# A change to a kernel

A Trainium2 kernel in raw Bass. Each change is traced through the code before it is run; then its result is given, and at the end why.

## The inputs

From the reference program:

~~~python
kernel_name = 'mk_conv_attn_hybrid_d2_conv_nchw96_f8f633'
~~~

The reference program's inputs, by name, type and shape:

~~~text
x: float32 [8, 96, 64, 64]
L0_conv_ln1_g: float32 [96]
L0_conv_ln1_b: float32 [96]
L0_conv_skip_scale: float32 [96]
L0_conv_ln2_g: float32 [96]
L0_conv_ln2_b: float32 [96]
L0_conv_skip_scale2: float32 [96]
L0_conv_in_proj_w: float32 [384, 96]
L0_conv_conv2d_w: float32 [192, 1, 3, 3]
L0_conv_conv2d_b: float32 [192]
L0_conv_x_proj_w: float32 [4, 38, 192]
L0_conv_dt_projs_w: float32 [4, 192, 6]
L0_conv_dt_projs_b: float32 [4, 192]
L0_conv_A_logs: float32 [768, 16]
L0_conv_Ds: float32 [768]
L0_conv_out_norm_g: float32 [192]
L0_conv_out_norm_b: float32 [192]
L0_conv_out_proj_w: float32 [96, 192]
L0_conv_cab_w1: float32 [32, 96, 3, 3]
L0_conv_cab_b1: float32 [32]
L0_conv_cab_w2: float32 [96, 32, 3, 3]
L0_conv_cab_b2: float32 [96]
L0_conv_ca_w1: float32 [3, 96, 1, 1]
L0_conv_ca_b1: float32 [3]
L0_conv_ca_w2: float32 [96, 3, 1, 1]
L0_conv_ca_b2: float32 [96]
L1_attn_Wqkv: float32 [96, 288]
L1_attn_bqkv: float32 [288]
L1_attn_Wff: float32 [96, 96]
L1_attn_bff: float32 [96]
L1_ffn_W1: float32 [384, 96]
L1_ffn_b1: float32 [384]
L1_ffn_W2: float32 [96, 384]
L1_ffn_b2: float32 [96]
~~~

## The kernel

This version passes the check below. Parts that the changes do not touch are left out, as marked.

~~~python
import concourse.bass as bass
import numpy as np
from concourse import mybir
from contextlib import ExitStack
F32 = mybir.dt.float32
BF16 = mybir.dt.bfloat16
F16 = mybir.dt.float16
F8 = mybir.dt.float8e5
ALU = mybir.AluOpType
ACT = mybir.ActivationFunctionType
AX_X = mybir.AxisListType.X
NB, C, H, W = 8, 96, 64, 64
L = H * W
DI = 2 * C
DA = 128
DR = DI - DA
NS = 16
RANK = 6
XR3 = 3 * (RANK + 2 * NS)
NDIR = 4
GROUPS = 32
HEADS = 6
HD = C // HEADS
HID = 4 * C
MT = HID // 128
SQ3 = 3
EPS = 1e-5
CH = 512
NCH = L // CH
RPC = CH // W
SC = 1024
NSC = L // SC
PAD = W + 2
CRR = 16
CRC = CRR * W
CONVR = H // CRR
SLOTS = 2
CREDIT = 4
RING = 6
CRING = 4
BRING = 2
LAG = 4
POOLED = (2, 5, 7, 10, 13, 15)
NP = len(POOLED)
PRE_AT = 2
DT_AT = (7, 9, 11)
Y_AT = 4
LN_EXP_SET = 6
def column_map():
    at, cols = 0, {}
    for name, shape in (
        ("conv_b", (2,)), ("conv_wr", (9,)), ("dt_b", (6,)), ("ln1", (2,)), ("on", (2, 2)),
        ("w_out", (2, C)), ("skip", (1,)), ("ln2", (2,)), ("cab1_b", (1,)), ("cab2_b", (1,)), ("skip2", (1,)), ("ca1", (SQ3,)), ("ca1_b", (1,)),
        ("ca2", (C,)), ("ca2_b", (1,)), ("wq_t", (C + 1,)), ("w_kv", (2 * C,)), ("w_ff", (C,)),
        ("bff_row", (C,)), ("b1", (MT,)), ("b2", (1,)),
        ("ident", (128,)), ("ones_c", (C,)), ("ones_di", (128,)), ("block3", (C,)), ("groups", (GROUPS,)),
        ("minus_ab", (2,)), ("heads", (C,)), ("shifts", (C,)), ("eps", (1,)), ("one", (1,)),
    ):
        cols[name] = (at, shape)
        at += int(np.prod(shape))
    return cols, at
def phase_columns():
    at, cols = 0, {}
    for name, shape in (("w_in", (512,)), ("w_x3", (NDIR, 3, XR3)), ("cab1", (3, C)), ("cab2", (3, C))):
        cols[name] = (at, shape)
        at += int(np.prod(shape))
    return cols, at
def setup_columns():
    at, cols = 0, {}
    for name, shape in (("conv_w", (9,)), ("a_log", (6, NS)), ("ds", (2, NDIR)), ("dt_w", (8, 128)), ("sel", (2, NS)), ("w1_t", (HID,)), ("w2_t", (MT, C))):
        cols[name] = (at, shape)
        at += int(np.prod(shape))
    return cols, at
def build(nc, x, weights, phase_weights, setup_weights, out, gate_dram, gn_dram):
    bc_dram = nc.dram_tensor("bc", (NDIR, 2, NS, L), F32, kind="Internal").ap()
    cols, n_cols = column_map()
    pcols, n_pcols = phase_columns()
    x3_col, post_col = pcols["w_x3"][0], pcols["cab1"][0]
    scols, n_scols = setup_columns()
    place = [(nc.sbuf_base + 31) // 32 * 32]
    def put(name, shape, dt):
        size = int(np.prod(shape[1:])) * (4 if dt == F32 else 2 if dt in (BF16, F16) else 1)
        t = nc.alloc_sbuf_tensor_at(name, shape, dt, offset=place[0])
        place[0] += (size + 31) // 32 * 32
        return t
    wt = put("wt", [128, n_cols], F32)
    conv_diag = put("conv_diag", [128, 9, 128], F32)
    sel = put("sel", [XR3, NS, 2 * 128], BF16)
    dt_w = put("dt_w", [XR3, 3, 8, 128], BF16)
    a_neg = put("a_neg", [128, 6, NS], F32)
    d_sum = put("d_sum", [128, 2], F32)
    w1_q = put("w1_q", [C, HID], F8)
    w2_q = put("w2_q", [128, MT, C], F8)
    b1_q8 = put("b1_q8", [128, MT], F8)
    b2_q8 = put("b2_q8", [C, 1], F8)
    b1_q = put("b1_q", [128, MT], F32)
    b2_q = put("b2_q", [C, 1], F32)
    carry = put("carry", [128, NS], F32)
    base = place[0]
    def at(name, shape, dt, offset):
        return nc.alloc_sbuf_tensor_at(name, shape, dt, offset=base + offset)
    KB16 = L * 4
    B0 = 6 * KB16
    PADB = (PAD * PAD * 4 + 31) // 32 * 32
    B1, B2, C0 = B0 + PADB, B0 + 2 * PADB, B0 + 3 * PADB
    def big(name, slot, parts=128):
        return at(name, [parts, L], F32, slot)
    def col(name, p=128, i=None):
        first, shape = cols[name]
        ap = wt[0:p, first:first + int(np.prod(shape))]
        if len(shape) == 2:
            ap = ap.rearrange("p (a b) -> p a b", a=shape[0])
        if len(shape) == 3:
            ap = ap.rearrange("p (a b c) -> p a b c", a=shape[0], b=shape[1])
        return ap if i is None else ap[:, i:i + 1]
    def phase_col(t, name, p=128):
        first, shape = pcols[name]
        first -= post_col if first >= post_col else x3_col if first >= x3_col else 0
        ap = t[0:p, first:first + int(np.prod(shape))]
        if len(shape) == 2:
            ap = ap.rearrange("p (a b) -> p a b", a=shape[0])
        if len(shape) == 3:
            ap = ap.rearrange("p (a b c) -> p a b c", a=shape[0], b=shape[1])
        return ap
    def scol(t, name, p=128):
        first, shape = scols[name]
        ap = t[0:p, first:first + int(np.prod(shape))]
        return ap.rearrange("p (a b) -> p a b", a=shape[0]) if len(shape) == 2 else ap
    x_tok = at("x_tok", [128, GROUPS, C], F32, B2 + 1536)
    x_nat = big("x_nat", C0 + 512, C)
    w_in_sb = at("w_in_sb", [128, x3_col], F32, KB16)
    gn_t = big("gn_t", 2 * KB16, C)
    cen1 = big("cen1", 3 * KB16, C)
    sq1 = big("sq1", 0, C)
    rs1 = big("rs1", 5 * KB16, C)
    pad = [at(f"pad{i}", [128, PAD, PAD], F32, o) for i, o in enumerate((B0, B1))]
    gate_a = big("gate_a", B2)
    gate_r = big("gate_r", 4 * KB16, DR)
    gn_small = at("gn_small", [C, 64], F32, C0)
    w_x3_sb = at("w_x3_sb", [128, post_col - x3_col], F32, C0 + 512)
    ua = big("ua", 0)
    ur = big("ur", KB16)
    parts = at("parts", [XR3, NDIR, L], BF16, 2 * KB16)
    conv_acc = big("conv_acc", 5 * KB16)
    hi = at("hi", [XR3, L], BF16, 4 * KB16)
    mid = at("mid", [XR3, L], BF16, 4 * KB16 + KB16 // 2)
    rests = [big(f"rest{i}", o, XR3) for i, o in enumerate((5 * KB16, B0))]
    ya = big("ya", 4 * KB16)
    yr = big("yr", 5 * KB16)
    KB4 = SC * 4
    scan_place = iter(range(B0, B0 + 64 * KB4, KB4))
    def scan_buf(name, ring=None):
        first = [next(scan_place) for _ in range(ring or 1)][0]
        return at(name, [128, SC] if ring is None else [128, ring, SC], F32, first)
    delta, du, relu_v, log_z, zexp = map(scan_buf, ("delta", "du", "relu_v", "log_z", "zexp"))
    decay, state, c_sb, b_sb, dbu = (scan_buf(n, r) for n, r in (("decay", 2), ("state", RING), ("c_sb", CRING),
                                                                 ("b_sb", BRING), ("dbu", BRING)))
    yrc = big("yrc", 0, DR)
    sqa = big("sqa", KB16)
# ... lines 160 to 194 left out
    with ExitStack() as ctx:
        ps2 = [ctx.enter_context(nc.psum_tensor(f"ps{i}", [128, SC], F32)) for i in range(4)]
# ... lines 197 to 201 left out
        conv_mm u_ready conv_r ur_ready xp_mm xp_hi xp_rest xp_mid xp_ready bc_stored_0 bc_stored_1
        pre_mm dt_abs dt_relu dt_exp dt_one dt_ln dt_low dt_high delta_sum delta_ready du_ready
        b_mm decayed dbu_ready dbu_pooled scanned carried weighted summed y_taken
        c_in_0 c_in_1 c_in_2 c_in_3 b_in_0 b_in_1
        back_in yr_mm yr_copied on_mean_mm on_centered on_squared on_var_mm on_log on_rsqrt on_unit on_affine
# ... lines 207 to 213 left out
        S = {n: ctx.enter_context(nc.semaphore(n)) for n in names}
# ... lines 215 to 224 left out
            def _(sp):
                sp.dma_start(wt[:, :], weights).then_inc(S["w_loaded"], 16)
                sp.dma_start(setup[:, :], setup_weights).then_inc(S["w_loaded"], 16)
                load_x(sp, 0, S["w_loaded"], S["w_loaded"])
                sp.wait_ge(S["w_loaded"], 48 + 16 * GROUPS)
            @block.scalar
            def _(act):
                act.wait_ge(S["w_loaded"], 48 + 16 * GROUPS)
                nc.scalar.activation(a_neg[:, :, :], scol(setup, "a_log"), ACT.Exp).then_inc(S["setup_act"], 1)
            @block.vector
            def _(dve):
                dve.wait_ge(S["w_loaded"], 48 + 16 * GROUPS)
                for t in range(9):
                    nc.vector.tensor_scalar(conv_diag[:, t, :], col("ident"), scol(setup, "conv_w")[:, t:t + 1],
                                            None, ALU.mult)
                for half in range(2):
                    nc.vector.tensor_copy(sel[:, :, half * 128:half * 128 + 128],
                                          scol(setup, "sel", XR3)[:, half, :].unsqueeze(2).broadcast_to([XR3, NS, 128]))
                src = scol(setup, "dt_w", XR3)
                nc.vector.tensor_copy(dt_w[:, 0, :, :], src).then_inc(S["setup_dve"], 1)
                dve.wait_ge(S["setup_dve"], 1)
                nc.vector.tensor_tensor(dt_r[:, :, :], src, dt_w[:, 0, :, :], ALU.subtract).then_inc(S["setup_dve"], 1)
                dve.wait_ge(S["setup_dve"], 2)
                nc.vector.tensor_copy(dt_w[:, 1, :, :], dt_r[:, :, :]).then_inc(S["setup_dve"], 1)
                dve.wait_ge(S["setup_dve"], 3)
                nc.vector.tensor_tensor(dt_w[:, 2, :, :], dt_r[:, :, :], dt_w[:, 1, :, :], ALU.subtract)
                nc.vector.tensor_reduce(d_sum[:, :], scol(setup, "ds"), AX_X, ALU.add)
                nc.vector.tensor_copy(w1_q[:, :], scol(setup, "w1_t", C), saturate=False)
                nc.vector.tensor_copy(w2_q[:, :, :], scol(setup, "w2_t"), saturate=False)
                nc.vector.tensor_copy(b1_q8[:, :], col("b1"), saturate=False).then_inc(S["setup_dve"], 1)
                nc.vector.tensor_copy(b2_q8[:, :], col("b2", C), saturate=False).then_inc(S["setup_dve"], 1)
                dve.wait_ge(S["setup_dve"], 5)
                nc.vector.tensor_copy(b1_q[:, :], b1_q8[:, :])
                nc.vector.tensor_copy(b2_q[:, :], b2_q8[:, :])
                dve.wait_ge(S["setup_act"], 1)
                nc.vector.tensor_scalar(a_neg[:, :, :], a_neg[:, :, :], -1.0, None, ALU.mult)
# ... lines 261 to 263 left out
        def sl(j):
            return slice(j * CH, (j + 1) * CH) if isinstance(j, int) else bass.ds(j * CH, CH)
        def rows(j, by=0):
            return slice(j * RPC + by, j * RPC + by + RPC) if isinstance(j, int) else bass.ds(j * RPC + by, RPC)
        def rc(ap):
            return ap.rearrange("p (r w) -> p r w", w=W)
# ... lines 270 to 287 left out
        def ln_root(act, j, bank, var_mm, root, logged, done, p=C):
# ... lines 289 to 295 left out
        def prep_a(img):
            bank = dict(zip(("turn0", "turn1", "mean", "za", "var", "zr", "xi", "xr"), sum(ps, [])))
            with nc.Block() as block:
                @block.sync
                def _(sp):
                    sp.dma_start(w_in_sb[:, :], phase_weights[:, 0:x3_col]).then_inc(S["w_in_loaded"], 16)
                    sp.wait_ge(S["gn_ready"], NCH)
                    sp.dma_start(gn_dram, gn_t[:, :]).then_inc(S["gn_stored"], 16)
                @block.gpsimd
                def _(pool):
                    for i in range(2):
                        pool.memset(pad[i][:, :, :], 0.0).then_inc(S["pads_zero"], 1)
                @block.scalar
                def _(act):
                    ln_exp_tables(act)
                    act.wait_ge(S["gn_mm"], 1)
                    act.activation(gn_small[:, 0:32], bank["xr"][0:C, 32:64], ACT.Ln,
                                   bias=col("eps", C)).then_inc(S["gn_act"], 1)
                    act.wait_ge(S["gn_act"], 1)
                    act.activation(gn_small[:, 0:32], gn_small[:, 0:32], ACT.Exp, scale=-0.5)\
                       .then_inc(S["gn_act"], 1)
                    def affine(j):
                        act.wait_ge(S["ln1_unit"], j + 1)
                        act.activation(cen1[:, sl(j)], cen1[:, sl(j)], ACT.Identity, bias=col("ln1", C, 1),
                                       scale=col("ln1", C, 0)).then_inc(S["ln1_ready"], 1)
                    def z_out(j):
                        act.wait_ge(S["za_mm"], j + 1)
                        act.copy(gate_a[:, sl(j)], bank["za"]).then_inc(S["za_out"], 1)
                        act.wait_ge(S["zr_mm"], j + 1)
                        act.copy(gate_r[:, sl(j)], bank["zr"][0:DR, :]).then_inc(S["zr_out"], 1)
                    staggered((1, lambda j: ln_square(act, j, cen1, S["ln1_centered"], sq1, S["ln1_squared"])),
                              (2, lambda j: ln_root(act, j, bank["var"], S["ln1_var_mm"], rs1, S["ln1_log"],
                                                    S["ln1_rsqrt"])),
                              (3, affine), (4, z_out))
# ... lines 330 to 372 left out
                def _(pe):
                    pe.wait_ge(S["gn_dve"], 1)
                    pe.matmul(bank["xi"][0:C, 0:1], col("block3", C), rs1[:, 64:65], start=True, stop=True)\
                      .then_inc(S["mean_mm"], 1)
                    pe.wait_ge(S["gn_dve"], 5)
                    pe.matmul(bank["xr"][0:C, 0:32], rs1[:, 128:224], col("groups", C), start=True, stop=True)
                    pe.matmul(bank["xr"][0:C, 32:64], rs1[:, 256:352], col("groups", C), start=True, stop=True)\
                      .then_inc(S["gn_mm"], 1)
                    pe.wait_ge(S["scales_ready"], 1)
                    pe.wait_ge(S["w_in_loaded"], 16)
                    w_in = phase_col(w_in_sb, "w_in", C)
                    def turn(j):
                        wait_free(pe, S["gn_scaled"], j, 2)
                        for q in range(4):
                            mm = pe.transpose(bank[f"turn{j % 2}"][0:C, q * 128:(q + 1) * 128], x_tok[:, 4 * j + q, :],
                                              col("ident"))
                        mm.then_inc(S["x_turned"], 1)
                    def in_proj(j):
                        pe.wait_ge(S["ln1_ready"], j + 1)
                        for name, lo, hi_ in (("xi", 0, 128), ("xr", 128, 256), ("za", 256, 384), ("zr", 384, 512)):
                            wait_free(pe, S[name + "_out"], j)
                            pe.matmul(bank[name], w_in[:, lo:hi_], cen1[:, sl(j)], start=True, stop=True)\
                              .then_inc(S[name + "_mm"], 1)
                    staggered((0, turn),
                              (1, lambda j: ln_sum(pe, j, gn_t, S["gn_ready"], bank["mean"], S["ln1_centered"],
                                                   S["ln1_mean_mm"])),
                              (2, lambda j: ln_sum(pe, j, sq1, S["ln1_squared"], bank["var"], S["ln1_log"],
                                                   S["ln1_var_mm"])),
                              (4, in_proj))
# ... lines 402 to 404 left out
                def _(sp):
                    sp.dma_start(w_x3_sb[:, :], phase_weights[:, x3_col:post_col]).then_inc(S["w_x3_loaded"], 16)
                    sp.wait_ge(S["gates_ready"], NCH)
                    sp.dma_start(gate_dram[0:DA, :], gate_a[:, :]).then_inc(S["gates_stored"], 16)
                    sp.dma_start(gate_dram[DA:DI, :], gate_r[:, :]).then_inc(S["gates_stored"], 16)
                    for k in range(NDIR):
                        sp.wait_ge(S["xp_rest"], (k + 1) * NCH + SLOTS)
                        for h in range(2):
                            sp.dma_start(bc_dram[k, h], rests[k % 2][3 * NS * h:3 * NS * h + NS, :])\
                              .then_inc(S[f"bc_stored_{k % 2}"], 16)
                    sp.wait_ge(S["gates_stored"], 32)
                    sp.wait_ge(S["gn_stored"], 16)
                    sp.wait_ge(S["bc_stored_0"], 64)
                    sp.wait_ge(S["bc_stored_1"], 64)
                @block.tensor
                def _(pe):
                    with pe.Fori(0, NCH // SLOTS) as pair_of:
                        for s in range(SLOTS):
                            j = pair_of * SLOTS + s
                            pe.wait_ge(S["u_ready"], j + 1)
                            for t in range(9):
                                mm = pe.matmul(ps[0][s], conv_diag[:, t, :],
                                               pad[0][:, rows(j, t // 3), t % 3:t % 3 + W],
                                               start=(t == 0), stop=(t == 8))
                            mm.then_inc(S["conv_mm"], 1)
                    pe.wait_ge(S["u_ready"], NCH + SLOTS)
                    pe.wait_ge(S["ur_ready"], CONVR)
                    pe.wait_ge(S["w_x3_loaded"], 16)
                    for k in range(NDIR):
                        with pe.Fori(0, NCH // SLOTS) as pair_of:
                            for s in range(SLOTS):
                                j = pair_of * SLOTS + s
                                by_col = ua[:, :].rearrange("p (h w) -> p w h", w=W)[:, rows(j), :]
                                pe.wait_ge(S["xp_rest"], k * NCH + j + 1)
                                o = ps[2][s][0:XR3, :]
                                pe.matmul(o, phase_col(w_x3_sb, "w_x3")[:, k, 0, :], ua[:, sl(j)], start=True, stop=False)
                                pe.matmul(rc(o), phase_col(w_x3_sb, "w_x3")[:, k, 1, :], by_col, start=False, stop=False)
                                pe.matmul(o, phase_col(w_x3_sb, "w_x3")[:, k, 2, :], ur[:, sl(j)],
                                          start=False, stop=True).then_inc(S["xp_mm"], 1)
                @block.scalar
                def _(act):
                    act.sem_inc(S["u_ready"], SLOTS)
                    with act.Fori(0, NCH // SLOTS) as pair_of:
                        for s in range(SLOTS):
                            j = pair_of * SLOTS + s
                            act.wait_ge(S["conv_mm"], j + 1)
                            act.activation(ua[:, sl(j)], ps[0][s], ACT.Silu, bias=col("conv_b", 128, 0))\
                               .then_inc(S["u_ready"], 1)
                            act.activation(gate_a[:, sl(j)], gate_a[:, sl(j)], ACT.Silu)
                            act.activation(gate_r[:, sl(j)], gate_r[:, sl(j)], ACT.Silu)\
                               .then_inc(S["gates_ready"], 1)
                        act.wait_ge(S["conv_r"], 9 * pair_of + 9)
                        part = bass.ds(pair_of * CRC, CRC)
                        act.activation(ur[0:DR, part], conv_acc[0:DR, part], ACT.Silu,
                                       bias=col("conv_b", 128, 1)[0:DR, :])
                        turned = ur[DR:128, :].rearrange("p (w h) -> p h w", h=H)[:, bass.ds(pair_of * CRR, CRR), :]
                        act.activation(turned, rc(conv_acc[DR:128, part]), ACT.Silu,
                                       bias=col("conv_b", 128, 1)[DR:128, :]).then_inc(S["ur_ready"], 1)
                    act.wait_ge(S["gates_stored"], 32)
                    act.wait_ge(S["gn_stored"], 16)
                    for k in range(NDIR):
                        with act.Fori(0, NCH // SLOTS) as pair_of:
                            for s in range(SLOTS):
                                j = pair_of * SLOTS + s
                                act.wait_ge(S["xp_mm"], k * NCH + j + 1)
                                act.copy(hi[:, sl(j)], ps[2][s][0:XR3, :]).then_inc(S["xp_hi"], 1)
                                act.wait_ge(S["xp_rest"], k * NCH + j + 1 + SLOTS)
                                act.copy(mid[:, sl(j)], rests[k % 2][:, sl(j)]).then_inc(S["xp_mid"], 1)
                @block.vector
                def _(dve):
                    with dve.Fori(0, CONVR) as j:
                        acc = rc(conv_acc[:, bass.ds(j * CRC, CRC)])
                        for t in range(9):
                            tap = pad[1][:, bass.ds(j * CRR + t // 3, CRR), t % 3:t % 3 + W]
                            weight = col("conv_wr")[:, t:t + 1]
                            if t == 0:
                                dve.tensor_scalar(acc, tap, weight, None, ALU.mult).then_inc(S["conv_r"], 1)
                            else:
                                dve.wait_ge(S["conv_r"], 9 * j + t)
                                dve.scalar_tensor_tensor(acc, tap, weight, acc, ALU.mult, ALU.add)\
                                   .then_inc(S["conv_r"], 1)
                    dve.sem_inc(S["xp_rest"], SLOTS)
                    for k in range(NDIR):
                        rest = rests[k % 2]
                        if k >= 2:
                            dve.wait_ge(S[f"bc_stored_{k % 2}"], 32)
                        with dve.Fori(0, NCH // SLOTS) as pair_of:
                            for s in range(SLOTS):
                                j = pair_of * SLOTS + s
                                dve.wait_ge(S["xp_hi"], k * NCH + j + 1)
                                dve.scalar_tensor_tensor(rest[:, sl(j)], hi[:, sl(j)], col("minus_ab", XR3, 0),
                                                         ps[2][s][0:XR3, :], ALU.mult, ALU.add)\
                                   .then_inc(S["xp_rest"], 1)
                                dve.wait_ge(S["xp_mid"], k * NCH + j + 1)
                                dve.scalar_tensor_tensor(parts[:, k, sl(j)], mid[:, sl(j)], col("minus_ab", XR3, 1),
                                                         rest[:, sl(j)], ALU.mult, ALU.add).then_inc(S["xp_ready"], 1)
        def scan():
            pb, pc, py = ps2[0:2], ps2[2], ps2[3]
            def chunk_at(eng, T, c):
                if isinstance(c, int):
                    return c if T < 3 else NSC - 1 - c
                return eng.snap(c if T < 3 else c * -1 + (NSC - 1))
            def span(first, n):
                return slice(first, first + n) if isinstance(first, int) else bass.ds(first, n)
            def chunk(t, T, at):
                if T % 3 == 1:
                    return t[:, :].rearrange("p (h w) -> p w h", w=W)[:, span(at * (SC // H), SC // H), :]
                return t[:, span(at * SC, SC)]
            def like(t, T):
                return t.rearrange("p (w h) -> p w h", h=H) if T % 3 == 1 else t
            def part_cols(at, k, q):
                return parts[:, k, span(at * SC + q * CH, CH)]
            def each_chunk(body, eng):
                for T in range(6):
                    body(T, 0, (T - 1, NSC - 1) if T > 0 else None, (T, 1))
                    with eng.Fori(1, NSC - 1) as c:
                        body(T, c, (T, c - 1), (T, c + 1))
                    body(T, NSC - 1, (T, NSC - 2), (T + 1, 0) if T < 5 else None)
            def c_landed(T, c, n):
                before = sum(32 if t % 3 == 2 else 16 for t in range(T)) * (NSC * NS // CRING)
                return (c * (NS // CRING) + (n // CRING + 1)) * (32 if T % 3 == 2 else 16) + before
            def b_landed(T, c, i):
                before = sum(32 if t % 3 == 2 else 16 for t in range(T)) * (NSC * NP // BRING)
                return (c * (NP // BRING) + (i // BRING + 1)) * (32 if T % 3 == 2 else 16) + before
            with nc.Block() as block:
                @block.sync
                def _(sp):
                    def spread_row(T, at, kind, n, dst, landed):
                        if T % 3 < 2:
                            sp.dma_start(dst, bc_dram[2 * (T // 3) + kind, T % 3, n:n + 1, span(at * SC, SC)]
                                         .broadcast_to([128, SC])).then_inc(S[landed], 16)
                        else:
                            for h in range(2):
                                sp.dma_start(dst[DR * h:DR * h + DR, :],
                                             bc_dram[2 * (T // 3) + kind, h, n:n + 1, span(at * SC, SC)]
                                             .broadcast_to([DR, SC])).then_inc(S[landed], 16)
                    def steps(T, c, previous, following):
                        g = c + T * NSC
                        at = chunk_at(sp, T, c)
                        for n in range(NS):
                            if n in POOLED:
                                i = POOLED.index(n)
                                sp.wait_ge(S["dbu_pooled"], g * NP + i - BRING + 1 + CREDIT)
                                spread_row(T, at, 0, n, b_sb[:, i % BRING, :], f"b_in_{i % BRING}")
                            sp.wait_ge(S["weighted"], g * NS + n - CRING + 1 + CREDIT)
                            spread_row(T, at, 1, n, c_sb[:, n % CRING, :], f"c_in_{n % CRING}")
                    each_chunk(steps, sp)
                @block.tensor
                def _(pe):
                    pe.sem_inc(S["summed"], CREDIT)
                    def spread(T, at, bank, n):
                        first = (0, 128, 64)[T % 3]
                        for q in range(2):
                            mm = pe.matmul(bank[:, q * CH:(q + 1) * CH], sel[:, n, first:first + 128],
                                           part_cols(at, 2 * (T // 3), q), start=True, stop=True)
                        return mm
                    def pre_dt(T, at):
                        ways = [(2 * (T // 3) + T % 3,) * 2] if T % 3 < 2 else \
                            [(2 * (T // 3) + h, 4 + 2 * (T // 3) + h) for h in range(2)]
                        for q in range(2):
                            for i, (k, w) in enumerate(ways):
                                for p in range(3):
                                    mm = pe.matmul(pc[:, q * CH:(q + 1) * CH], dt_w[:, p, w, :],
                                                   part_cols(at, k, q), start=(i == 0 and p == 0),
                                                   stop=(i == len(ways) - 1 and p == 2))
                        mm.then_inc(S["pre_mm"], 1)
                    def add_up(g, n):
                        if n == 0:
                            pe.wait_ge(S["y_taken"], g + CREDIT)
                        pe.wait_ge(S["weighted"], g * NS + n + 1 + CREDIT)
                        for q in range(2):
                            mm = pe.matmul(py[:, q * CH:(q + 1) * CH], col("ident"),
                                           state[:, n % RING, q * CH:(q + 1) * CH],
                                           start=(n == 0), stop=(n == NS - 1))
                        mm.then_inc(S["summed"], 1)
                    def steps(T, c, previous, following):
                        g = c + T * NSC
                        at = chunk_at(pe, T, c)
                        for n in range(NS):
                            if n not in POOLED:
                                pe.wait_ge(S["scanned"], g * NS + n - 1 + CREDIT)
                                spread(T, at, pb[n % 2], n).then_inc(S["b_mm"], 1)
                            if n >= LAG:
                                add_up(g, n - LAG)
                            elif previous:
                                add_up(g - 1, NS + n - LAG)
                            if n == PRE_AT and following:
                                next_at = chunk_at(pe, *following)
                                pe.wait_ge(S["delta_ready"], g + 1)
                                pe.wait_ge(S["du_ready"], g + 1)
                                pre_dt(following[0], next_at)
                    pre_dt(0, 0)
                    each_chunk(steps, pe)
                    for n in range(NS - LAG, NS):
                        add_up(6 * NSC - 1, n)
                @block.scalar
                def _(act):
                    ln_exp_tables(act)
                    act.sem_inc(S["carried"], CREDIT)
                    def carry_on(T, g, n):
                        last = SC - 1 if T < 3 else 0
                        act.wait_ge(S["scanned"], g * NS + n + 1 + CREDIT)
                        act.copy(carry[:, n:n + 1], state[:, n % RING, last:last + 1]).then_inc(S["carried"], 1)
                    def softplus_abs(T, g):
                        bias = col("dt_b", 128, T)
                        act.wait_ge(S["pre_mm"], g + 1)
                        act.activation(zexp[:, :], pc[:, :], ACT.Abs, bias=bias).then_inc(S["dt_abs"], 1)
                    def softplus_relu(T, g):
                        act.activation(relu_v[:, :], pc[:, :], ACT.Relu, bias=col("dt_b", 128, T))\
                           .then_inc(S["dt_relu"], 1)
                    def softplus_exp(g):
                        act.wait_ge(S["dt_abs"], g + 1)
                        act.activation(zexp[:, :], zexp[:, :], ACT.Exp, scale=-1.0).then_inc(S["dt_exp"], 1)
                    def softplus_one(g):
                        act.wait_ge(S["dt_exp"], g + 1)
                        act.wait_ge(S["dt_relu"], g + 1)
                        act.activation(pc[:, :], zexp[:, :], ACT.Identity, bias=col("one")).then_inc(S["dt_one"], 1)
                    def softplus_ln(g):
                        act.activation(log_z[:, :], zexp[:, :], ACT.Ln, bias=col("one")).then_inc(S["dt_ln"], 1)
                    def delta_out(g):
                        act.wait_ge(S["delta_sum"], g + 1)
                        act.wait_ge(S["decayed"], g * NS)
                        act.copy(delta[:, :], pc[:, :]).then_inc(S["delta_ready"], 1)
                    def steps(T, c, previous, following):
                        g = c + T * NSC
                        for n in range(NS):
                            if n == 0:
                                act.wait_ge(S["delta_ready"], g + 1)
                            act.wait_ge(S["scanned"], g * NS + n - 1 + CREDIT)
                            act.activation(pb[n % 2][:, :] if n in POOLED else decay[:, n % 2, :], delta[:, :], ACT.Exp,
                                           scale=a_neg[:, T, n:n + 1]).then_inc(S["decayed"], 1)
                            if n > 0:
                                carry_on(T, g, n - 1)
                            elif previous:
                                carry_on(previous[0], g - 1, NS - 1)
                            if following:
                                if n == PRE_AT + 1:
                                    softplus_abs(following[0], g + 1)
                                if n == PRE_AT + 2:
                                    softplus_relu(following[0], g + 1)
                                    softplus_exp(g + 1)
                                if n == PRE_AT + 3:
                                    softplus_one(g + 1)
                                if n == PRE_AT + 4:
                                    softplus_ln(g + 1)
                                if n == NS - 1:
                                    delta_out(g + 1)
                    softplus_abs(0, 0)
                    softplus_relu(0, 0)
                    softplus_exp(0)
                    softplus_one(0)
                    softplus_ln(0)
                    act.wait_ge(S["delta_sum"], 1)
                    act.copy(delta[:, :], pc[:, :]).then_inc(S["delta_ready"], 1)
                    each_chunk(steps, act)
                    carry_on(5, 6 * NSC - 1, NS - 1)
                @block.vector
                def _(dve):
                    for q in ("scanned", "y_taken"):
                        dve.sem_inc(S[q], CREDIT)
                    def u_of(T, at):
                        return chunk(ur if T % 3 == 2 else ua, T, at)
                    def softplus_low(g):
                        dve.wait_ge(S["dt_one"], g + 1)
                        dve.scalar_tensor_tensor(pc[:, :], pc[:, :], 1.0, zexp[:, :], ALU.subtract, ALU.subtract)\
                           .then_inc(S["dt_low"], 1)
                    def softplus_high(g):
                        dve.wait_ge(S["dt_low"], g + 1)
                        dve.tensor_tensor(pc[:, :], relu_v[:, :], pc[:, :], ALU.subtract).then_inc(S["dt_high"], 1)
                    def softplus_sum(g):
                        dve.wait_ge(S["dt_high"], g + 1)
                        dve.wait_ge(S["dt_ln"], g + 1)
                        dve.tensor_tensor(pc[:, :], log_z[:, :], pc[:, :], ALU.add).then_inc(S["delta_sum"], 1)
                    def next_du(T, at, g):
                        dve.wait_ge(S["delta_ready"], g + 1)
                        dve.wait_ge(S["dbu_pooled"], g * NP + CREDIT)
                        dve.tensor_tensor(like(du[:, :], T), like(pc[:, :], T), u_of(T, at), ALU.mult)\
                           .then_inc(S["du_ready"], 1)
                    def take_y(T, at, g):
                        y = chunk(yr if T % 3 == 2 else ya, T, at)
                        dve.wait_ge(S["summed"], g * NS + NS + CREDIT)
                        if T in (0, 2):
                            d = d_sum[:, 0:1] if T == 0 else d_sum[:, 1:2]
                            dve.scalar_tensor_tensor(y, u_of(T, at), d, py[:, :], ALU.mult, ALU.add)\
                               .then_inc(S["y_taken"], 1)
                        else:
                            dve.tensor_tensor(y, y, like(py[:, :], T), ALU.add).then_inc(S["y_taken"], 1)
                    def steps(T, c, previous, following):
                        g = c + T * NSC
                        before = (previous[0], chunk_at(dve, *previous)) if previous else None
                        after = (following[0], chunk_at(dve, *following)) if following else None
                        way = slice(None, None, 1 if T < 3 else -1)
                        fresh = isinstance(c, int) and c == 0
                        for n in range(NS):
                            if n in POOLED:
                                dve.wait_ge(S["dbu_pooled"], g * NP + POOLED.index(n) + 1 + CREDIT)
                                rate, what = pb[n % 2][:, way], dbu[:, POOLED.index(n) % BRING, way]
                            else:
                                dve.wait_ge(S["b_mm"], g * (NS - NP) + sum(m not in POOLED for m in range(n + 1)))
                                if n == 0:
                                    dve.wait_ge(S["du_ready"], g + 1)
                                dve.tensor_tensor(pb[n % 2][:, :], pb[n % 2][:, :], du[:, :], ALU.mult)\
                                   .then_inc(S["dbu_ready"], 1)
                                dve.wait_ge(S["dbu_ready"], g * (NS - NP) + sum(m not in POOLED for m in range(n + 1)))
                                rate, what = decay[:, n % 2, way], pb[n % 2][:, way]
                            if n == NS - 1 and after:
                                next_du(*after, g + 1)
                            dve.wait_ge(S["decayed"], g * NS + n + 1)
                            if n >= RING:
                                dve.wait_ge(S["summed"], g * NS + n - RING + 1 + CREDIT)
                            elif n < NS % RING:
                                dve.wait_ge(S["summed"], g * NS + n - NS % RING + 1 + CREDIT)
                            if not fresh:
                                dve.wait_ge(S["carried"], (g - 1) * NS + n + 1 + CREDIT)
                            dve.tensor_tensor_scan(state[:, n % RING, way], rate, what,
                                                   0.0 if fresh else carry[:, n:n + 1], ALU.mult, ALU.add)\
                               .then_inc(S["scanned"], 1)
                            if n == Y_AT and before:
                                take_y(*before, g - 1)
                            if after:
                                if n == DT_AT[0]:
                                    softplus_low(g + 1)
                                if n == DT_AT[1]:
                                    softplus_high(g + 1)
                                if n == DT_AT[2]:
                                    softplus_sum(g + 1)
                    softplus_low(0)
                    softplus_high(0)
                    softplus_sum(0)
                    dve.wait_ge(S["delta_ready"], 1)
                    dve.tensor_tensor(du[:, :], pc[:, :], u_of(0, 0), ALU.mult).then_inc(S["du_ready"], 1)
                    each_chunk(steps, dve)
                    take_y(5, 0, 6 * NSC - 1)
                @block.gpsimd
                def _(pool):
                    pool.sem_inc(S["weighted"], CREDIT)
                    pool.sem_inc(S["dbu_pooled"], CREDIT)
                    def times_b(T, c, i):
                        g = c + T * NSC
                        pool.wait_ge(S["du_ready"], g + 1)
                        pool.wait_ge(S[f"b_in_{i % BRING}"], b_landed(T, c, i))
                        last = POOLED[i - BRING] if i >= BRING else POOLED[i - BRING] - NS
                        pool.wait_ge(S["scanned"], g * NS + last + 1 + CREDIT)
                        pool.tensor_tensor(dbu[:, i % BRING, :], b_sb[:, i % BRING, :], du[:, :], ALU.mult)\
                            .then_inc(S["dbu_pooled"], 1)
                    def steps(T, c, previous, following):
                        g = c + T * NSC
                        for n in range(NS):
                            if n + 2 in POOLED:
                                times_b(T, c, POOLED.index(n + 2))
                            pool.wait_ge(S["carried"], g * NS + n + 1 + CREDIT)
                            pool.wait_ge(S[f"c_in_{n % CRING}"], c_landed(T, c, n))
                            pool.tensor_tensor(state[:, n % RING, :], state[:, n % RING, :], c_sb[:, n % CRING, :],
                                               ALU.mult).then_inc(S["weighted"], 1)
                    each_chunk(steps, pool)
        def post_a(img):
            bank = dict(zip(("yr", "on_mean", "on_var", "out", "ln2_mean", "ln2_var", "cab1_0", "cab1_1"),
                            sum(ps, [])))
            with nc.Block() as block:
                @block.sync
                def _(sp):
                    sp.dma_start(gate_a2[:, :], gate_dram[0:DA, :]).then_inc(S["back_in"], 16)
                    sp.dma_start(gate_r2[:, :], gate_dram[DA:DI, :]).then_inc(S["back_in"], 16)
                    sp.dma_start(gn_2[:, :], gn_dram).then_inc(S["back_in"], 16)
                    sp.dma_start(post_w[:, :], phase_weights[:, post_col:n_pcols]).then_inc(S["post_w_loaded"], 16)
                    sp.wait_ge(S["x1_ready"], NCH)
                    sp.dma_start(x_nat2[:, :], img(xv)).then_inc(S["x_back"], 16)
                @block.tensor
                def _(pe):
                    first = cols["ident"][0] + DR
                    hi_ = wt[:, first:first + 128]
                    def fold(j):
                        turned = yr[:, :].rearrange("p (w h) -> p h w", h=H)[:, rows(j), :]
                        wait_free(pe, S["yr_copied"], j)
                        pe.matmul(bank["yr"], col("ident"), yr[:, sl(j)], start=True, stop=False)
                        pe.matmul(rc(bank["yr"]), hi_, turned, start=False, stop=True).then_inc(S["yr_mm"], 1)
                    def sum_192(j, a, r, name, ready, freed, done):
                        pe.wait_ge(ready, j + 1)
                        wait_free(pe, freed, j)
                        pe.matmul(bank[name], col("ones_di"), a[:, sl(j)], start=True, stop=False)
                        pe.matmul(bank[name], col("ones_di", DR), r[:, sl(j)],
                                  start=False, stop=True).then_inc(done, 1)
                    def out_proj(j):
                        pe.wait_ge(S["gated"], j + 1)
                        wait_free(pe, S["x1_ready"], j)
                        pe.matmul(bank["out"][0:C, :], col("w_out")[:, 0, :], ya[:, sl(j)], start=True, stop=False)
                        pe.matmul(bank["out"][0:C, :], col("w_out", DR)[:, 1, :], yrc[:, sl(j)],
                                  start=False, stop=True).then_inc(S["out_mm"], 1)
                    staggered((0, fold),
                              (1, lambda j: sum_192(j, ya, yrc, "on_mean", S["yr_copied"], S["on_centered"],
                                                    S["on_mean_mm"])),
                              (2, lambda j: sum_192(j, sqa, sqr, "on_var", S["on_squared"], S["on_log"],
                                                    S["on_var_mm"])),
                              (4, out_proj),
                              (5, lambda j: ln_sum(pe, j, x1, S["x1_ready"], bank["ln2_mean"], S["ln2_centered"],
                                                   S["ln2_mean_mm"])),
                              (6, lambda j: ln_sum(pe, j, sq2, S["ln2_squared"], bank["ln2_var"], S["ln2_log"],
                                                   S["ln2_var_mm"])))
                    pe.wait_ge(S["post_w_loaded"], 16)
                    pe.wait_ge(S["cpad_zero"], 2)
                    def cab1(j):
                        pe.wait_ge(S["ln2_ready"], min(j + 2, NCH))
                        wait_free(pe, S["sides_out"], j, 2)
                        for t in range(3):
                            mm = pe.matmul(bank[f"cab1_{j % 2}"][0:C, :], phase_col(post_w, "cab1", C)[:, t, :],
                                           cpad[:, rows(j, t), :], start=(t == 0), stop=(t == 2))
                        mm.then_inc(S["cab1_mm"], 1)
                    def cab1_sum(j):
                        pe.wait_ge(S["side_zero"], 2)
                        pe.wait_ge(S["sides_out"], j + 1)
                        wait_free(pe, S["gelu_out"], j, 2)
                        pe.matmul(ps[2][j % 2][0:C, :], col("shifts", C), side[:, sl(j)],
                                  start=True, stop=True).then_inc(S["side_mm"], 1)
                    def cab2(j):
                        pe.wait_ge(S["gelu_out"], min(j + 2, NCH))
                        wait_free(pe, S["cb_out"], j, 2)
                        for t in range(3):
                            mm = pe.matmul(ps[0][j % 2][0:C, :], phase_col(post_w, "cab2", C)[:, t, :],
                                           hs[:, rows(j, t), :], start=(t == 0), stop=(t == 2))
                        mm.then_inc(S["cab2_mm"], 1)
                    staggered((0, cab1), (1, cab1_sum), (3, cab2))
                    pe.wait_ge(S["pooled"], NCH + 1)
                    pe.matmul(ps[1][0][0:SQ3, 0:1], col("ca1", C), small[0:C, 16:17], start=True, stop=True)\
                      .then_inc(S["ca1_mm"], 1)
                    pe.wait_ge(S["ca1_out"], 1)
                    pe.matmul(ps[1][1][0:C, 0:1], col("ca2", SQ3), small[0:SQ3, 17:18], start=True, stop=True)\
                      .then_inc(S["ca2_mm"], 1)
                @block.scalar
                def _(act):
                    ln_exp_tables(act)
                    def yr_copy(j):
                        act.wait_ge(S["yr_mm"], j + 1)
                        act.copy(yrc[:, sl(j)], bank["yr"][0:DR, :]).then_inc(S["yr_copied"], 1)
                    def on_square(j):
                        act.wait_ge(S["on_centered"], j + 1)
                        act.activation(sqa[:, sl(j)], ya[:, sl(j)], ACT.Square)
                        act.activation(sqr[:, sl(j)], yrc[:, sl(j)], ACT.Square).then_inc(S["on_squared"], 1)
                    def on_affine(j):
                        act.wait_ge(S["on_unit"], j + 1)
                        act.activation(ya[:, sl(j)], ya[:, sl(j)], ACT.Identity, bias=col("on")[:, 0, 1:2],
                                       scale=col("on")[:, 0, 0:1])
                        act.activation(yrc[:, sl(j)], yrc[:, sl(j)], ACT.Identity, bias=col("on", DR)[:, 1, 1:2],
                                       scale=col("on", DR)[:, 1, 0:1]).then_inc(S["on_affine"], 1)
                    def ln2_affine(j):
                        act.wait_ge(S["ln2_unit"], j + 1)
                        act.activation(cpad[:, rows(j, 1), :], rc(cen2[:, sl(j)]), ACT.Identity,
                                       bias=col("ln2", C, 1), scale=col("ln2", C, 0)).then_inc(S["ln2_ready"], 1)
# ... lines 852 to 881 left out
                def _(pool):
                    pool.wait_ge(S["gated"], NCH)
                    pool.memset(cpad[:, 0:1, :], 0.0).then_inc(S["cpad_zero"], 1)
                    pool.memset(cpad[:, H + 1:H + 2, :], 0.0).then_inc(S["cpad_zero"], 1)
                    pool.memset(hs[:, :, :], 0.0).then_inc(S["hs_zero"], 1)
# ... lines 887 to 937 left out
        def post_b(img, b):
            bank = dict(zip(("t1_mean", "t1_var", "kv0", "kv1", "kvt", "m", "f"), sum(ps, [])))
            bank.update(zip(("attn", "t2_mean", "t2_var", "y", "h0", "h1", "h2"), sum(ps, [])))
            with nc.Block() as block:
                @block.sync
                def _(sp):
                    load_x(sp, sp.snap((b + 1) % NB), S["x_nat_in"], S["x_tok_in"])
                    with sp.Fori(0, 4) as i:
                        sp.wait_ge(S["y_ready"], (i + 1) * 2)
                        sp.dma_start(img(ov)[:, bass.ds(i * 2 * CH, 2 * CH)], x3[:, bass.ds(i * 2 * CH, 2 * CH)])\
                          .then_inc(S["stored"], 16)
                    sp.wait_ge(S["stored"], 64)
                    sp.wait_ge(S["x_nat_in"], 16)
                    sp.wait_ge(S["x_tok_in"], 16 * GROUPS)
# ... lines 952 to 1007 left out
                def _(act):
                    ln_exp_tables(act)
                    def kv_copy(j):
                        for i in (2 * j, 2 * j + 1):
                            act.wait_ge(S["kv_mm"], i + 1)
                            act.copy(kv[:, 2 * i:2 * i + 2, :],
                                     bank[f"kv{i % 2}"][:, 0:4 * C].rearrange("p (t c) -> p t c", t=2))\
                               .then_inc(S["kv_copied"], 1)
                    staggered((0, lambda j: ln_square(act, j, cen3, S["t1_centered"], sq3, S["t1_squared"])),
                              (1, lambda j: ln_root(act, j, bank["t1_var"], S["t1_var_mm"], rs3, S["t1_log"],
                                                    S["t1_rsqrt"])),
                              (3, kv_copy))
                    act.wait_ge(S["m_mm"], 1)
                    act.copy(m_sb[:, :], bank["m"][0:C, 0:C]).then_inc(S["m_out"], 1)
                    def half(j):
                        if j >= 2:
                            act.wait_ge(S["h_biased"], j - 1)
                        for m in range(MT):
                            act.wait_ge(S["h_mm"], j * MT + m + 1)
                            act.copy(h16[:, j % 2, m, :], bank[f"h{m}"]).then_inc(S["h_half"], 1)
                    def quantise(j):
                        act.wait_ge(S["h_biased"], j + 1)
                        if j >= 2:
                            act.wait_ge(S["y_mm"], j - 1)
                        act.activation(h8[:, j % 2, :, :], h16b[:, j % 2, :, :], ACT.Copy, saturate=False)\
                           .then_inc(S["h_quant"], 1)
                    def y_half(j):
                        act.wait_ge(S["y_mm"], j + 1)
                        if j >= 2:
                            act.wait_ge(S["y_biased"], j - 1)
                        act.copy(y16[:, j % 2, :], bank["y"][0:C, :]).then_inc(S["y_half"], 1)
                    staggered((2, lambda j: ln_square(act, j, cen3, S["t2_centered"], sq3, S["t2_squared"])),
                              (3, lambda j: ln_root(act, j, bank["t2_var"], S["t2_var_mm"], rs3, S["t2_log"],
                                                    S["t2_rsqrt"])),
                              (5, half), (6, quantise), (7, y_half))
                @block.gpsimd
                def _(pool):
                    pool.memset(tn[C:C + 1, :], 1.0).then_inc(S["tn_one"], 1)
# ... lines 1046 to 1093 left out
            def img(ap):
                return ap[bass.ds(b, 1)].rearrange("a c l -> (a c) l")
# ... lines 1096 to 1102 left out
                def _(sp):
                    for n in names:
                        sp.sem_clear(S[n])
def pack(inputs):
# ... lines 1107 to 1135 left out
    for k in range(NDIR):
        half = slice(DR * (k % 2), DR * (k % 2) + DR)
        T, TR = 3 * (k // 2) + k % 2, 3 * (k // 2) + 2
# ... lines 1139 to 1201 left out
def kernel(**inputs):
# ... lines 1203 to 1209 left out
    aps = [nc.dram_tensor(k, a.shape, _mybir.dt.from_np(a.dtype), kind="ExternalInput").ap() for k, a in arrays.items()]
    out = nc.dram_tensor("out", (NB, C, H, W), F32, kind="ExternalOutput").ap()
    gates = nc.dram_tensor("gates", (DI, L), F32, kind="Internal").ap()
    gn = nc.dram_tensor("gn", (C, L), F32, kind="Internal").ap()
# ... lines 1214 to 1217 left out
~~~

## The check

Each version is built for the chip and then run in the instruction-level simulator with its race detector on. The run must end, and the outputs must be finite and agree with the reference within bounds. A version can fail by a data race, a semaphore race, a deadlock, NaN or inf, wrong values, a read of memory that it has not written, or a refusal by the build. The simulator fills memory that was never written with NaN and refuses most reads of bytes that still belong to an earlier tile.

## Change 1, to the kernel above

~~~diff
--- before.py
+++ after.py
@@ -39,7 +39,8 @@
 RING = 6
 CRING = 4
 BRING = 2
-LAG = 4
+LAG = 5
+B_AHEAD = 4
 POOLED = (2, 5, 7, 10, 13, 15)
 NP = len(POOLED)
 PRE_AT = 2
@@ -542,12 +543,18 @@
                         g = c + T * NSC
                         at = chunk_at(sp, T, c)
                         for n in range(NS):
-                            if n in POOLED:
-                                i = POOLED.index(n)
-                                sp.wait_ge(S["dbu_pooled"], g * NP + i - BRING + 1 + CREDIT)
-                                spread_row(T, at, 0, n, b_sb[:, i % BRING, :], f"b_in_{i % BRING}")
                             sp.wait_ge(S["weighted"], g * NS + n - CRING + 1 + CREDIT)
                             spread_row(T, at, 1, n, c_sb[:, n % CRING, :], f"c_in_{n % CRING}")
+                            if n + B_AHEAD in POOLED:
+                                spread_b(T, at, g, POOLED.index(n + B_AHEAD))
+                            if n + B_AHEAD - NS in POOLED and following:
+                                spread_b(following[0], chunk_at(sp, *following), g + 1,
+                                         POOLED.index(n + B_AHEAD - NS))
+                    def spread_b(T, at, g, i):
+                        sp.wait_ge(S["dbu_pooled"], g * NP + i - BRING + 1 + CREDIT)
+                        spread_row(T, at, 0, POOLED[i], b_sb[:, i % BRING, :], f"b_in_{i % BRING}")
+                    for i in range(sum(m < B_AHEAD for m in POOLED)):
+                        spread_b(0, 0, 0, i)
                     each_chunk(steps, sp)
                 @block.tensor
                 def _(pe):
@@ -622,7 +629,7 @@
                     def softplus_ln(g):
                         act.activation(log_z[:, :], zexp[:, :], ACT.Ln, bias=col("one")).then_inc(S["dt_ln"], 1)
                     def delta_out(g):
-                        act.wait_ge(S["delta_sum"], g + 1)
+                        act.wait_ge(S["du_ready"], g + 1)
                         act.wait_ge(S["decayed"], g * NS)
                         act.copy(delta[:, :], pc[:, :]).then_inc(S["delta_ready"], 1)
                     def steps(T, c, previous, following):
@@ -654,7 +661,7 @@
                     softplus_exp(0)
                     softplus_one(0)
                     softplus_ln(0)
-                    act.wait_ge(S["delta_sum"], 1)
+                    act.wait_ge(S["du_ready"], 1)
                     act.copy(delta[:, :], pc[:, :]).then_inc(S["delta_ready"], 1)
                     each_chunk(steps, act)
                     carry_on(5, 6 * NSC - 1, NS - 1)
@@ -676,7 +683,7 @@
                         dve.wait_ge(S["dt_ln"], g + 1)
                         dve.tensor_tensor(pc[:, :], log_z[:, :], pc[:, :], ALU.add).then_inc(S["delta_sum"], 1)
                     def next_du(T, at, g):
-                        dve.wait_ge(S["delta_ready"], g + 1)
+                        dve.wait_ge(S["delta_sum"], g + 1)
                         dve.wait_ge(S["dbu_pooled"], g * NP + CREDIT)
                         dve.tensor_tensor(like(du[:, :], T), like(pc[:, :], T), u_of(T, at), ALU.mult)\
                            .then_inc(S["du_ready"], 1)
@@ -731,7 +738,7 @@
                     softplus_low(0)
                     softplus_high(0)
                     softplus_sum(0)
-                    dve.wait_ge(S["delta_ready"], 1)
+                    dve.wait_ge(S["delta_sum"], 1)
                     dve.tensor_tensor(du[:, :], pc[:, :], u_of(0, 0), ALU.mult).then_inc(S["du_ready"], 1)
                     each_chunk(steps, dve)
                     take_y(5, 0, 6 * NSC - 1)
~~~

### Trace

1. The hunks, in order.
   - Constants: `LAG` goes from 4 to 5, which alters PE's `add_up` placement. `B_AHEAD = 4` is new.
   - SP `steps`: the `b_sb` load for state n moves to step n-4, after the `c_sb` load. The new `spread_b` waits on `dbu_pooled`, writes `b_sb[i % 2]` and increments `b_in_0/1`. One prologue load is added.
   - ACT `delta_out`: waits `du_ready` instead of `delta_sum`. It reads `pc` (PSUM) and writes `delta`.
   - ACT prologue: the same swap, for value 1.
   - DVE `next_du`: waits `delta_sum` instead of `delta_ready`. It reads `pc` and writes `du`.
   - DVE prologue: the same swap.

2. LAG inside a chunk. PE at step n does `spread(n)` if n is unpooled, then `add_up(g, n - 5)` for n>=5. DVE's scan n>=6 waits `summed >= g*NS + n - RING + 1 + CREDIT`, meaning sum n-6 is done. Sum n-6 is issued at PE step n-1. Scan 6 needs sum 0, at step 5; scan 15 needs sum 9, at step 14. PE's `spread(n)` waits for `g*NS + n - 1` scans, so scan n-2. Step n-1 therefore depends at most on scan n-3, plus weighting n-6, and for n=6 also on the `y_taken` wait, taken up in step 4. No loop forms.

3. LAG across chunks. Does scan 0 to 3 of chunk g wait on a sum PE can only issue later? The wait `n - NS % RING + 1` with `NS % RING` = 4 asks for the previous chunk's sum 12+n. `add_up(g - 1, NS + n - 5)` gives sum 11 at step 0, 12 at step 1, 13 at 2, 14 at 3, 15 at 4.
   - Scan 0 needs step 1: `spread(1)` asks for g*16 scans, all from the previous chunk.
   - Scan 1 needs step 2, which is pooled and has no spread. The `pre_dt` waits come after its `add_up`.
   - Scan 2 needs step 3: `spread(3)` asks for scans 0 and 1.
   - Scan 3 needs step 4: `spread(4)` asks for scans 0 to 2, and the sum needs weighting 15 of the old chunk. That weighting needs `carried`, which ACT issues at its step 0 after scan 15.
   Every dependency points backward, with no slack to spare at scan 3 but no cycle. Scans 4 and 5 reuse slots 4 and 5 (old states 10 and 11), already covered by scan 3's wait for sum 15.

4. `py` reuse. `add_up(g, 0)` now sits at PE step 5 and waits `y_taken >= g + CREDIT`. `take_y` of g-1 comes on DVE after scan 4 and needs old sum 15, from PE step 4. Scan 4 needs `b_mm` of 4, issued at step 4 before that. So step 5 is released, and the start=True write to `py` follows the DVE read. In chunk 0 `previous` is None and the credits (4) satisfy scans 0 to 3. The epilogue `range(NS - LAG, NS)` yields 11 to 15, matching the last in-loop sum, 15-5 = 10.

5. Which step loads which row? With POOLED (2,5,7,10,13,15), `n + 4 in POOLED` holds at n = 1, 3, 6, 9, 11 for i = 1 to 5. `n - 12 in POOLED` holds only at n = 14, i = 0 of the following chunk. The prologue count `m < 4` is 1, so i=0 of chunk 0. Every (chunk, i) is loaded once, in order 0 to 5. Slots alternate, so the per-slot counts in `b_landed` still match: three per chunk, at 16, or 32 where T%3==2. At a T boundary `following` is (T+1, 0), so `spread_row` uses the new T, row and `at`, matching the increments. The last chunk has None and loads nothing extra.

6. `b_sb` overwrite. Loading i waits for `g*NP + i - 1` products, so product i-2 is complete; that product is the slot's last reader. For i=0 of g+1 this is 6g+5 products, so product 4 of chunk g, in slot 0. For i=1 it is all six, so product 5, in slot 1. The earlier Pool read is complete before the DMA is issued.
   That product had itself waited for the earlier transfer's full count, so no two successive loads of one slot share `b_in` while in flight. The Trainium skill on DMA warns of exactly that sharing: with two transfers in flight on one semaphore, early engine completions can satisfy a wait. For T%3==2 the two halves are waited together, at their total of 32, so that danger is absent.

7. Can SP stall ahead of a `c_sb` load Pool needs? SP step 1 waits product 5 of the old chunk, Pool step 13; c up to old 15 is already issued. Step 3 waits product 0, Pool step 0; c 0 to 3 are issued. Step 6 waits product 1 (Pool step 3), step 9 product 2 (Pool step 5), step 11 product 3 (Pool step 8), step 14 product 4 (Pool step 11). Each precedes, in Pool order, a weighting whose c is already loaded. The products' own rows were issued two loads earlier, for example b 2 at SP step 3 for product 2. No cycle.

8. Names and registers. `spread_b` is defined after `steps` but before `each_chunk(steps, sp)` calls it, so the closure resolves. `chunk_at(sp, *following)` takes ints or a Fori expression, as PE's `next_at` does. Its range in the loop is c+1 <= 3, and 3-(c+1) >= 0 for T >= 3.

9. The `du`/`delta` swap. DVE at n=15: `next_du(*after, g + 1)` waits `delta_sum >= g + 2`, incremented by its own `softplus_sum` at n=11. It also waits `dbu_pooled >= (g+1)*6 + CREDIT`, so Pool has finished reading old `du`. ACT at n=15 issues exp 15, `carry_on` 14, then waits `du_ready >= g + 2`. DVE's du product comes before its wait for scan 15 and needs nothing of `delta_out`. Is there a cycle through PE? PE's `pre_dt` waits both semaphores only at step 2 of the next chunk. The prologue is likewise linear: `softplus_sum(0)`, du, `delta`.

10. PSUM order on `pc`. The Trainium skill on PSUM says VectorE and ScalarE reads of one bank collide even read against read. Here `du_ready` fires on completion of DVE's read and ACT's copy waits for it, so the order is reversed but kept. `pre_dt` waits `delta_ready` and `du_ready`, so PE overwrites after both.
    DVE's same-engine read of `pc` after its own write has the `delta_sum` wait. Did `delta_sum` protect anything on ACT? Later rewrites of `zexp`, `relu_v` and `log_z` follow `pre_mm`, hence `delta_ready`, hence `du_ready`, which follows `delta_sum`, `dt_high` and `dt_low`. `delta` itself is still guarded by `decayed >= g*NS`.

11. Weighing. Nothing traced fails. The riskiest new access is the early `b_sb` DMA across chunk boundaries, closed by `sp.wait_ge(S["dbu_pooled"], g * NP + i - BRING + 1 + CREDIT)`. The tightest chain is scan 3 on old sum 15, released by PE step 4. The forecast is that this version passes.

Verdict before the run: it passes the check (chance of passing: 92 in 100).

### Result

The version passed the check. It also gave the right result on a Trainium2 chip.

## Why change 1 passed

A near version failed with a data race:

~~~text
PsumBankConflict: PSUM bank conflict (core 0): Activation READ(ps2) and the earlier DVE READ(ps2) both use PSUM bank 4, partitions 0-31, and nothing orders them: the earlier instruction is DVE instruction #189 and engine Activation is only synchronized with DVE instructions through #188.
Prior Instruction I-7597 : DVE TensorTensor wait:S[delta_sum]>=1 out=[dt.float32@du_86_set:[[1024, 128], [1, 1024]]] in=[dt.float32@ps2_set:[[1024, 128], [1, 1024]], dt.float32@ua_75_set:[[4096, 128], [1, 1024]]] op=AluOpType.mult  update:S[du_ready]++1
[cut]
~~~

From that version to this one:

~~~diff
--- before.py
+++ after.py
@@ -630,5 +630,5 @@
                         act.activation(log_z[:, :], zexp[:, :], ACT.Ln, bias=col("one")).then_inc(S["dt_ln"], 1)
                     def delta_out(g):
-                        act.wait_ge(S["delta_sum"], g + 1)
+                        act.wait_ge(S["du_ready"], g + 1)
                         act.wait_ge(S["decayed"], g * NS)
                         act.copy(delta[:, :], pc[:, :]).then_inc(S["delta_ready"], 1)
@@ -662,5 +662,5 @@
                     softplus_one(0)
                     softplus_ln(0)
-                    act.wait_ge(S["delta_sum"], 1)
+                    act.wait_ge(S["du_ready"], 1)
                     act.copy(delta[:, :], pc[:, :]).then_inc(S["delta_ready"], 1)
                     each_chunk(steps, act)
~~~

The weak point is `pc`. ACT's `act.copy(delta[:, :], pc[:, :])` and DVE's `du` product both read these PSUM banks. Before the change, DVE waited for `delta_ready`, so it read after ACT. The change lets DVE start at `delta_sum`, and ACT's copy must then come after it. `act.wait_ge(S["du_ready"], 1)`, and `act.wait_ge(S["du_ready"], g + 1)` in `delta_out`, do that: `du_ready` is incremented by the product itself, on completion.

In the near version ACT still waited for `delta_sum`, the same count that releases DVE. Its message names the prologue product, `wait:S[delta_sum]>=1`, as DVE instruction #189, and says ACT is synchronized only through #188, likely the sum that increments `delta_sum`. Both reads use bank 4, the first of `ps2[2]`'s two. The loop's pair has the same gap; the message does not name it.

The rule is in the message and in the Trainium skill on PSUM: two engines may not touch one bank and quadrant at once, reads against reads included. On a chip the near version could therefore raise `PSUM_COLLISION` and return wrong data (not run).

The moved `b_sb` loads hold by `sp.wait_ge(S["dbu_pooled"], g * NP + i - BRING + 1 + CREDIT)`.

The trace in hindsight. The forecast was right. Step 10 decided it: it stated that reads collide and that `du_ready` fires on completion of DVE's read, which is the order that the near version lacked. Step 9 showed that the swap makes no cycle, since DVE's `du` product needs nothing of `delta_out`. Recounted: the sums at LAG 5 (11 to 15 carried over at steps 0 to 4), the loads at n = 1, 3, 6, 9, 11 and 14, and the product steps 13, 0, 3, 5, 8, 11. None rested on left-out lines. Step 11 ranked the `b_sb` load as riskiest, while the near version failed at `pc`. The pass settles the deadlock questions of steps 3, 7 and 9 for these inputs.

To carry over. When one of two engines that read the same PSUM bank gets an earlier wait, check that the other is now ordered after the first one's read, for example by a wait for a semaphore which that read itself increments; waiting only for the common producer leaves the two reads unordered.
